# A change to a kernel

A Trainium2 kernel in raw Bass. Each change is traced through the code before it is run; then its result is given, and at the end why.

## The inputs

From the reference program:

~~~python
kernel_name = 'mk_decoder_preln_d4_seqx_r8_a9a95b'
~~~

The reference program's inputs, by name, type and shape:

~~~text
x: float32 [8, 256, 128]
ctx_1024: float32 [8, 256, 128]
fside_BxSxS2_0: float32 [8, 256, 256]
mask_BxSxS2_ik1: int32 [8, 256, 256]
mask_Bx1xSxS2_ik1: int32 [8, 1, 256, 256]
L0_attn_Wq: float32 [128, 128]
L0_attn_bq: float32 [128]
L0_attn_Wk: float32 [128, 128]
L0_attn_bk: float32 [128]
L0_attn_Wv: float32 [128, 128]
L0_attn_bv: float32 [128]
L0_attn_Wo: float32 [128, 128]
L0_attn_bo: float32 [128]
L0_attn_token_positions: int32 [256]
L0_xattn_wq_k: float32 [128, 128]
L0_xattn_wq_b: float32 [128]
L0_xattn_wk_k: float32 [128, 128]
L0_xattn_wk_b: float32 [128]
L0_xattn_wv_k: float32 [128, 128]
L0_xattn_wv_b: float32 [128]
L0_xattn_wo_k: float32 [128, 128]
L0_xattn_wo_b: float32 [128]
L0_ffn_centroids: float32 [8, 128]
L0_ffn_w1: float32 [8, 128, 512]
L0_ffn_b1: float32 [8, 512]
L0_ffn_w2: float32 [8, 512, 128]
L0_ffn_b2: float32 [8, 128]
L0_ffn_gamma: float32 [8, 128]
L0_ffn_beta: float32 [8, 128]
L1_attn_W_q: float32 [128, 128]
L1_attn_W_k: float32 [128, 128]
L1_attn_W_v: float32 [128, 128]
L1_attn_W_o: float32 [128, 128]
L1_xattn_WQ: float32 [128, 128]
L1_xattn_bQ: float32 [128]
L1_xattn_WK: float32 [128, 128]
L1_xattn_bK: float32 [128]
L1_xattn_WV: float32 [128, 128]
L1_xattn_bV: float32 [128]
L1_xattn_WO: float32 [128, 128]
L1_xattn_bO: float32 [128]
L1_ffn_w_gate: float32 [128, 8]
L1_ffn_b_gate: float32 [8]
L1_ffn_W1: float32 [8, 128, 512]
L1_ffn_b1: float32 [8, 512]
L1_ffn_W2: float32 [8, 512, 128]
L1_ffn_b2: float32 [8, 128]
L2_attn_norm_weight: float32 [128]
L2_attn_w_qkv: float32 [384, 128]
L2_attn_temperature: float32 [8, 1, 1]
L2_attn_w_out: float32 [128, 128]
L2_xattn_Wq: float32 [128, 128]
L2_xattn_Wk: float32 [128, 128]
L2_xattn_Wv: float32 [128, 128]
L2_ffn_Wr: float32 [8, 128]
L2_ffn_br: float32 [8]
L2_ffn_W1: float32 [8, 512, 128]
L2_ffn_b1: float32 [8, 512]
L2_ffn_W2: float32 [8, 128, 512]
L2_ffn_b2: float32 [8, 128]
L3_attn_W_in: float32 [642, 128]
L3_attn_conv_w: float32 [384, 1, 4]
L3_attn_conv_b: float32 [384]
L3_attn_A_log: float32 [2]
L3_attn_dt_bias: float32 [2]
L3_attn_D_skip: float32 [2]
L3_attn_W_out: float32 [128, 256]
L3_xattn_Wq: float32 [128, 128]
L3_xattn_bq: float32 [128]
L3_xattn_Wk: float32 [128, 128]
L3_xattn_bk: float32 [128]
L3_xattn_Wv: float32 [128, 128]
L3_xattn_bv: float32 [128]
L3_xattn_Wo: float32 [128, 128]
L3_xattn_bo: float32 [128]
L3_ffn_gate: float32 [8, 128]
L3_ffn_corr_bias: float32 [8]
L3_ffn_w1: float32 [8, 64, 64]
L3_ffn_w2: float32 [8, 64, 64]
L3_ffn_fc1_w: float32 [64, 128]
L3_ffn_fc2_w: float32 [128, 64]
L3_ffn_up_w: float32 [512, 128]
L3_ffn_down_w: float32 [128, 512]
~~~

## The kernel

This version passes the check below. Parts that the changes do not touch are left out, as marked.

~~~python
from contextlib import ExitStack
import concourse.bass as bass
import numpy as np
from concourse import mybir
F32 = mybir.dt.float32
BF16 = mybir.dt.bfloat16
I32 = mybir.dt.int32
ALU = mybir.AluOpType
ACT = mybir.ActivationFunctionType
ENGINE = mybir.EngineType
AX = mybir.AxisListType.X
P = 128
B, S, D = 8, 256, 128
NSEQ = 2
NPASS = B // NSEQ
NT = NSEQ * S
T = NT // P
TS = S // P
ALL_TILES = B * TS
H, DH = 16, 8
HP = H // 2
DEPTH = 3
E, F = 8, 512
FC = F // P
BLOCKS = 24
# ... lines 26 to 40 stand in the diff
WEIGHTS["L2a"] = [("L2a_qkv", 3 * P), ("L2a_out", P), ("L2a_norm", 1), ("L2a_temp", 1), ("block_diag", P)]
WEIGHTS["L2x"] = [("L2x_q", P), ("L2x_qs", P), ("L2x_k", P), ("L2x_ks", P), ("L2x_v", P),
# ... lines 43 to 50 left out
    out, at = {}, 0
# ... lines 52 to 58 left out
HOME = {name: k for k, st in enumerate(STAGES) for name, _ in WEIGHTS[st]}
# ... lines 60 to 82 left out
class Step:
    def __init__(self, eng, sem):
        self.eng, self.sem, self.n = eng, sem, 0
    def mark(self, ins):
        self.n += 1
        return ins.then_inc(self.sem, 1)
    def __call__(self, ins):
        self.mark(ins)
        self.eng.wait_ge(self.sem, self.n)
class Core:
    def __init__(self, nc, ctx, dram):
        self.nc, self.dram = nc, dram
        self.sem = {n: ctx.enter_context(nc.semaphore(n)) for n in SEMS}
        sb = lambda name, shape, dt=F32: ctx.enter_context(nc.sbuf_tensor(name, shape, dt))
        self.X = sb("X", [P, B * TS, D])
        self.ctxT = sb("ctxT", [P, B * S])
        self.W = sb("W", [P, width(COMMON)])
        self.stage_W = [sb(f"stage_W{k}", [P, STAGE_COLS]) for k in range(2)]
# ... lines 101 to 107 stand in the diff
        self.PS = ctx.enter_context(nc.psum_tensor("PS", [P, 8, 512], F32))
    def buffers(self, stack):
        st = STAGES[self.at]
        return lambda name, shape, dt=F32: stack.enter_context(self.nc.sbuf_tensor(f"{st}_{name}", shape, dt))
    def w(self, name, rows=P):
        a, b = COLS[name]
        src = self.W if name in dict(COMMON) else self.stage_W[HOME[name] % 2]
        return src[0:rows, a:b]
def load_next_weights(core, sp):
    if core.at + 1 < len(STAGES):
        st = STAGES[core.at + 1]
# ... lines 119 to 123 left out
def end_pass(core, eng, go):
    eng.drain().then_inc(core.sem["iter_done"], 1)
    eng.wait_ge(core.sem[go], 1)
    eng.sem_clear(core.sem[go])
# ... lines 128 to 133 left out
def ln_buffers(core, c, tiles=T, turned=True):
    sb = core.buffers(c)
    return dict(st=sb("ln_st", [P, tiles, 6]), mv=sb("ln_mv_", [P, 2, tiles, 2]), lnv=sb("ln_lnv", [P, 2, tiles]),
                r0=sb("ln_r0_", [P, 2, tiles]), sq=sb("ln_sq", [P, 2, tiles]), w=sb("ln_w", [P, 2, tiles]),
                r=sb("ln_r", [P, 2, tiles]), xn=sb("xn", [P, tiles, D]),
                xT=sb("xT", [P, tiles * P]) if turned else None)
def tokens_of(core, it):
    return core.X[:, bass.ds(it * T, T), :]
def dve_norm_stats(core, dve, step, L, src, n, tiles, slot=0, rms=False, eps=EPS):
# ... lines 143 to 146 left out
    dve.wait_ge(s["dve_step"], step.n)
    for t in range(tiles):
        step.mark(v.bn_aggr(mv[:, t, :], L["st"][:, t, :]))
    dve.wait_ge(s["dve_step"], step.n)
# ... lines 151 to 154 left out
def dve_norm_apply(core, dve, step, L, src, dst, ready, n, tiles, slot=0, rms=False):
# ... lines 156 to 163 left out
    for t in range(tiles):
        r = L["r"][:, slot, t:t + 1]
        ops = (r, None, ALU.mult) if rms else (mv[:, t, 0:1], r, ALU.subtract, ALU.mult)
        v.tensor_scalar(dst[:, t, :], src(t), *ops).then_inc(ready, 1)
def dve_layernorm(core, dve, step, L, src, dst, ready, n=0, rms=False, eps=EPS, tiles=T):
    dve_norm_stats(core, dve, step, L, src, n, tiles, n, rms, eps)
    dve_norm_apply(core, dve, step, L, src, dst, ready, n, tiles, n, rms)
def act_layernorm(core, act, step, L, n=0, slot=None):
# ... lines 172 to 183 left out
def act_copy(core, act, out, src, wait, n, done):
    act.wait_ge(wait, n)
    core.nc.scalar.activation(out, src, ACT.Copy).then_inc(done, 1)
def dve_residual(core, dve, it, add, wait, base=None):
# ... lines 188 to 190 left out
def attention(core, sts):
    nc, s, PS, w = core.nc, core.sem, core.PS, core.w
    ROPE, MASKED, GATED = ("L0a", "L1a"), ("L0x", "L1x"), ("L0x",)
# ... lines 194 to 200 stand in the diff
    any_masked = any(st in MASKED for st in sts)
    any_gated = any(st in GATED for st in sts)
    any_rope = any(st in ROPE for st in sts)
    gated_from = next((i for i, (st, b) in enumerate(items) if st in GATED), N)
    xb_from = next((i for i, (st, b) in enumerate(items) if st != "L1a"), N)
    hi_from = next((i for i, (st, b) in enumerate(items) if st not in ROPE), N)
# ... lines 207 to 216 stand in the diff
        i, r = divmod(n - off, PER)
        return i if r == 0 and 0 <= i < N else None
    def unit(n, off, span=PER):
        i, r = divmod(n - off, PER)
# ... lines 221 to 230 stand in the diff
        lnv, r0, nsq, rstd = sb("lnv", [P, TS]), sb("r0", [P, TS]), sb("nsq", [P, TS]), sb("rstd", [P, TS])
        xn = sb("xn", [P, TS, D])
# ... lines 233 to 245 stand in the diff
        rden = sb("rden", [P, TS * H])
        A, attT = sb("A", [P, TS, D]), sb("attT", [P, S])
        Xb = sb("Xb", [P, TS, D])
        if any_masked:
            msk = sb("msk", [P, 2, TS, S], I32)
# ... lines 251 to 258 stand in the diff
        set_up = core.n_setup + (4 if any_gated else 3)
        core.n_setup = set_up
        image = {n: core.dram[n + "_image"] for n in "qk"}
# ... lines 262 to 267 stand in the diff
                load_next_weights(core, sp)
                if sts[0] == "L1a":
                    load_ffn(core, sp, "L1")
                sp.wait_ge(s["image_set"], 16 * 6)
                def parts_out(i, what, ready):
                    sp.wait_ge(s[ready], i + 1)
                    if i >= 2:
                        sp.wait_ge(s[f"{what}_stack{(i - 2) % DEPTH}"], 32 * ((i - 2) // DEPTH + 1))
# ... lines 276 to 282 left out
                    for slot, n, src in runs:
                        sp.dma_start(out[:, slot:slot + n, :], src).then_inc(s[f"{what}_image{i % 2}"], 16)
                def stack_in(i, what):
                    buf = i % DEPTH
                    sp.wait_ge(s[f"{what}_image{i % 2}"], 48 * (i // 2 + 1))
                    for par in range(2):
                        rows = image[what][i % 2].rearrange("s (r d p) t -> r s d (p t)", r=2, d=DH)[par]
                        to = Kst[64 * par:64 * par + 64, buf] if what == "k" else Qm[64 * par:64 * par + 64, buf, par]
                        sp.dma_start(to.rearrange("p h t -> p (h t)"), rows).then_inc(s[f"{what}_stack{buf}"], 16)
                for n in SLOTS:
# ... lines 293 to 307 left out
                    i = at(n, GATE_IN)
                    if i is not None and items[i][0] in GATED:
# ... lines 310 to 320 stand in the diff
                        if i == 0:
                            sp.wait_ge(s["setup"], set_up)
                        stack_in(i, "k")
                        stack_in(i, "q")
                    i = at(n, MAX_IN)
# ... lines 326 to 340 left out
            def _(pool):
                g = nc.gpsimd
# ... lines 343 to 350 stand in the diff
                    step(g.tensor_tensor(nsq[:, :], nsq[:, :], var[:, :], ALU.mult))
# ... lines 352 to 355 left out
                    for t in range(TS):
# ... lines 357 to 382 stand in the diff
                    m = i - masked_from
                    pool.wait_ge(s["mask_in"], 32 * (m + 1))
                    if m >= DEPTH:
                        pool.wait_ge(s["st_psum"], PER * (i - DEPTH + 1))
                    ops = (0.0, -BIG, ALU.is_equal, ALU.mult) if st == "L1x" else (2.0 ** 31, -2.0 ** 31, ALU.mult, ALU.add)
                    for k in range(2):
                        ins = g.tensor_scalar(neg[:, i % DEPTH, k], msk[:, k], *ops)
                    ins.then_inc(s["neg_ready"], 1)
                def gate(i, v):
# ... lines 392 to 406 stand in the diff
                        cut_max(i)
                    i = at(n, NORM)
# ... lines 409 to 419 stand in the diff
                    i = at(n, XB)
# ... lines 421 to 430 left out
            def _(pe):
# ... lines 432 to 435 left out
                def bank_empty(n, bank):
                    off, sem = max((o for o in emptied if f_bank(o[0]) == bank and before(n, o[0])),
                                   key=lambda o: PER * (before(n, o[0]) - 1) + o[0], default=(None, None))
                    if sem:
                        pe.wait_ge(s[sem], before(n, off))
# ... lines 441 to 446 left out
                def project(i, bank, n, what):
# ... lines 448 to 453 left out
                    src = xT[:, i % DEPTH] if st in ROPE or what == "q" else ctxT(b)
                    ins = mm(PS[:, bank, 0:S], w(f"{st}_w{what}"), src, start=True, stop=True, **free)
                    if st in ROPE:
                        ins = mm(PS[:, bank, S:2 * S], w(f"{st}_w{what}s"), src, start=False, stop=True, **free)
                    ins.then_inc(s[what + "_psum"], 1)
                def project_v(i, bank, n):
                    st, b = items[i]
# ... lines 461 to 468 stand in the diff
                    bank_empty(n, bank)
                    for t in range(TS):
                        ins = tr(PS[:, bank, t * 64:t * 64 + 64].bitcast(BF16),
# ... lines 472 to 483 stand in the diff
                    bank_empty(n, bank)
# ... lines 485 to 496 left out
                def scores(i, u):
                    st, b = items[i]
                    buf, hp, tt = i % DEPTH, u // 2, u % 2
                    if u == 0:
                        pe.wait_ge(s[f"k_stack{buf}"], 32 * (i // DEPTH + 1))
                        pe.wait_ge(s[f"q_stack{buf}"], 32 * (i // DEPTH + 1))
                        if st in MASKED:
                            pe.wait_ge(s["neg_ready"], i - masked_from + 1)
                    if PER * i + u >= 2:
                        pe.wait_ge(s["s_max"], PER * i + u - 1)
                    causal = st in ROPE
                    nk = (tt + 1) * P if causal else S
                    bank = S_BANK + tt
# ... lines 510 to 526 stand in the diff
                        pe.wait_ge(s["p_ready"], PER * i + v - 1)
                    causal = st in ROPE
                    q0 = kt * P if causal else 0
                    nq = S - q0
                    o = PS[:, T_BANK + v % 2, 0:2 * nq].rearrange("p (a q) -> p a q", a=2)
# ... lines 532 to 535 left out
                    if st in MASKED:
                        ins = mm(o, core.ident_b[:, :], neg[:, buf, 1, kt].unsqueeze(1).broadcast_to([P, 2, S]),
                                 start=False, stop=True, **free)
                    ins.then_inc(s["st_psum"], 1)
# ... lines 540 to 568 stand in the diff
                    if i is not None:
                        scores(i, u)
                    i, v = unit(n, TLAG)
# ... lines 572 to 579 stand in the diff
                    i = at(n, K)
                    if i is not None:
                        project(i, f_bank(K), n, "k")
# ... lines 583 to 602 left out
            def _(act):
                a = nc.scalar.activation
                def first_part(i, what, bank):
# ... lines 606 to 608 left out
                    if i > 0:
                        act.wait_ge(s[f"{what}_image{(i - 1) % 2}"], 48 * ((i - 1) // 2 + 1))
                    a(part[what][:, 0, :], PS[:, bank, 0:S], ACT.Identity, bias=w(f"{st}_b{what}"))\
                        .then_inc(s[what + "_hi"], 1)
                def exponentials(i, v):
                    st, b = items[i]
# ... lines 615 to 622 stand in the diff
                    i, v = unit(n, TLAG)
# ... lines 624 to 638 left out
                    if i is not None:
                        act.wait_ge(s["xT_psum"], i + 1)
                        if i >= DEPTH:
                            act.wait_ge(s["v_psum"], i - DEPTH + 1)
                        a(xT[:, i % DEPTH], PS[:, f_bank(XT), 0:S], ACT.Copy).then_inc(s["xT_ready"], 1)
# ... lines 644 to 650 left out
                    if i is not None:
# ... lines 652 to 654 left out
                        a(mT[:, :], PS[:, f_bank(MT), 0:P].bitcast(BF16), ACT.Copy).then_inc(s["mT_ready"], 1)
                    i = at(n, AT + 1)
                    if i is not None:
                        act.wait_ge(s["aT_psum"], i + 1)
# ... lines 659 to 678 stand in the diff
                    dve.wait_ge(s[what + "_psum"], i + 1)
                    if i > 0:
                        dve.wait_ge(s[what + "_parts"], i)
# ... lines 682 to 684 left out
                    ins.then_inc(s[what + "_read"], 1)
                def take_rest(i, what, bank):
# ... lines 687 to 689 left out
                    if i > 0:
                        dve.wait_ge(s[what + "_parts"], i)
                    v.scalar_tensor_tensor(rest[what][:, :], PS[:, bank, 0:S], w(f"{st}_b{what}"), part[what][:, 0, :],
                                           ALU.add, ALU.subtract).then_inc(s[what + "_read"], 1)
                def take_v(i, bank):
# ... lines 695 to 733 stand in the diff
                        st, b = items[i]
# ... lines 735 to 749 left out
                    i = at(n, VAR)
# ... lines 751 to 756 stand in the diff
                    i = at(n, K + 2)
                    if i is not None and items[i][0] not in ROPE:
                        take_rest(i, "k", f_bank(K))
                    i = at(n, Q + 1)
                    if i is not None and items[i][0] in ROPE:
                        rotate(i, "q", f_bank(Q))
# ... lines 763 to 768 stand in the diff
                    i = at(n, SEL + 1)
                    if i is not None:
                        dve.wait_ge(s["heads_psum"], i + 1)
                        v.reciprocal(rden[:, :].unsqueeze(2), heads()[:, :, DH:DH + 1]).then_inc(s["den_done"], 1)
# ... lines 773 to 790 left out
def experts(core, st):
    nc, s, PS, w = core.nc, core.sem, core.PS, core.w
# ... lines 793 to 797 left out
    TT = ALL_TILES
    LOOPS = 2
    NB = BLOCKS // LOOPS
    STORE = NB // 3
    H_BANK, T_BANK, Y_BANK = 0, 2, 4
    with ExitStack() as c:
        sb = core.buffers(c)
# ... lines 805 to 807 left out
        mx, mc, gain = (sb(n, [P, TT]) for n in ("mx", "mc", "gain"))
        PAD = TT // 2
# ... lines 810 to 826 left out
        with nc.Block() as block:
            @block.sync
            def _(sp):
# ... lines 830 to 832 left out
                for q in range(BLOCKS // 4):
                    part = slice(4 * q, 4 * q + 4)
                    sp.dma_start(xs[:, part, :], rows[:, part, :]).then_inc(s[f"sorted_in{q}"], 16)
                out = core.dram["sorted_out"].rearrange("(b p) d -> p b d", p=P)
                with sp.Fori(0, LOOPS) as it:
                    for q in range(NB // STORE):
                        sp.wait_ge(s["y_ready"], STORE * (q + 1))
                        part = bass.ds(it * NB + q * STORE, STORE)
                        sp.dma_start(out[:, part, :], xs[:, part, :]).then_inc(s["y_out"], 16)
# ... lines 842 to 863 left out
            def _(pe):
# ... lines 865 to 879 left out
                mm(PS[:, 5, 0:TT * E], w("ones"), flat, start=True, stop=True, **free).then_inc(s["cum_psum"], 1)
# ... lines 881 to 921 left out
            def _(act):
# ... lines 923 to 932 left out
                if st == "L0f":
                    act.wait_ge(s["gexp_in"], 1)
                    a(gain[:, :], mx[:, :], ACT.Exp, scale=-1.0).then_inc(s["gexp_out"], 1)
# ... lines 936 to 957 left out
            def _(dve):
# ... lines 959 to 978 left out
                step(v.tensor_tensor(sc[:, :, :], eq[:, :, :], bt(w("countdown")), ALU.mult))
# ... lines 980 to 1032 left out
                with dve.Fori(0, LOOPS) as it:
# ... lines 1034 to 1036 left out
                    for j in range(NB + 2):
                        if j < NB:
                            if j >= 2:
                                dve.wait_ge(s["z_psum"], j - 1)
                            src = xsT[:, bass.ds((it * NB + j) * P, P)]
# ... lines 1042 to 1070 left out
def channel_attention(core):
    nc, s, PS, w = core.nc, core.sem, core.PS, core.w
    with ExitStack() as c:
        sb = core.buffers(c)
# ... lines 1075 to 1077 left out
        junk = sb("junk", [P, S])
# ... lines 1079 to 1212 left out
def retention(core):
    nc, s, PS, w = core.nc, core.sem, core.PS, core.w
    with ExitStack() as c:
        sb = core.buffers(c)
        L = ln_buffers(core, c, ALL_TILES)
        t1, t2, rot = (sb(n, [P, 2, NT]) for n in ("t1", "t2", "rot"))
# ... lines 1219 to 1221 left out
        with nc.Block() as block:
# ... lines 1223 to 1235 left out
            def _(pe):
# ... lines 1237 to 1245 left out
                with pe.Fori(0, NPASS) as it:
                    part = bass.ds(it * NT, NT)
# ... lines 1248 to 1252 left out
                    for b in range(NSEQ):
                        q0 = b * S
# ... lines 1255 to 1304 left out
def state_space(core):
    nc, s, PS, w = core.nc, core.sem, core.PS, core.w
    NH = 2
    PAD = TAPS - 1
    QW = S + P
    with ExitStack() as c:
        sb = core.buffers(c)
# ... lines 1312 to 1333 left out
        with nc.Block() as block:
# ... lines 1335 to 1358 left out
            def _(pe):
# ... lines 1360 to 1363 left out
                for t in range(ALL_TILES):
                    pe.wait_ge(s["xT_ready"], t // 4 + 1)
                    q0 = PAD + (t % TS) * P
# ... lines 1367 to 1370 left out
                with pe.Fori(0, NPASS) as it:
# ... lines 1372 to 1401 left out
                    for b in range(NSEQ):
                        q0 = b * S
# ... lines 1404 to 1523 left out
def latent_experts(core):
    nc, s, PS, w = core.nc, core.sem, core.PS, core.w
    NR = 4
    NK = NR + 4
    RING = 3
    with ExitStack() as c:
        sb = core.buffers(c)
# ... lines 1531 to 1534 left out
        mx, mc = sb("mx", [P, ALL_TILES]), sb("mc", [P, ALL_TILES])
# ... lines 1536 to 1541 left out
        with nc.Block() as block:
# ... lines 1543 to 1556 left out
            def _(pe):
# ... lines 1558 to 1571 left out
                with pe.Fori(0, NPASS) as it:
                    part = bass.ds(it * NT, NT)
# ... lines 1574 to 1584 left out
                    for i, k in enumerate(ORDER):
                        if i >= RING:
                            pe.wait_ge(s["h_raw"], i - RING + 1)
# ... lines 1588 to 1611 left out
            def _(act):
# ... lines 1613 to 1619 left out
                act.wait_ge(s["setup"], core.n_setup)
# ... lines 1621 to 1624 left out
                with act.Fori(0, NPASS) as it:
                    act_copy(core, act, lat[:, :], PS[:, 4, :], s["a_out"], 1, s["a_in"])
                    for i, k in enumerate(ORDER):
                        act.wait_ge(s["z_psum"], i + 1)
                        if i >= RING:
                            act.wait_ge(s["h_ready"], i - RING + 1)
                        a(hs[:, i % RING, :], PS[:, i % RING, :], ACT.Relu).then_inc(s["h_raw"], 1)
# ... lines 1632 to 1635 left out
            def _(dve):
# ... lines 1637 to 1639 left out
                def hidden(dve, i):
                    k = ORDER[i]
                    dve.wait_ge(s["h_raw"], i + 1)
                    if i >= RING:
                        dve.wait_ge(s["h_used"], i - RING + 1)
# ... lines 1645 to 1656 left out
                    step(v.tensor_tensor(sc[:, :, :], eq[:, :, :], bt(w("countdown")), ALU.mult))
# ... lines 1658 to 1672 left out
                dve.wait_ge(s["dve_step"], step.n)
# ... lines 1674 to 1686 left out
                v.tensor_tensor(wt[:, :, :], oh[:, :, :], bc(mx[:, :]), ALU.mult).then_inc(s["gate_mask"], 1)
# ... lines 1688 to 1694 left out
def start(core):
    nc, s, PS, w = core.nc, core.sem, core.PS, core.w
    with ExitStack() as c:
        ctx_tok = c.enter_context(nc.sbuf_tensor("ctx_tok_", [P, B * TS, D], F32))
        zeros = c.enter_context(nc.sbuf_tensor("zeros", [P, D], F32))
        still = c.enter_context(nc.sbuf_tensor("still", [P, 2, S], BF16))
        with nc.Block() as block:
            @block.sync
            def _(sp):
# ... lines 1704 to 1709 left out
                sp.dma_start(core.dram["sorted_in"].rearrange("(b p) d -> p b d", p=P),
                             zeros[:, :].unsqueeze(1).broadcast_to([P, BLOCKS, D])).then_inc(s["rows_zero"], 16)
# ... lines 1712 to 1722 left out
            def _(pool):
                nc.gpsimd.memset(zeros[:, :], 0.0).then_inc(s["rows_zero"], 1)
# ... lines 1725 to 1741 left out
            def _(dve):
# ... lines 1743 to 1749 stand in the diff
    nc, s = core.nc, core.sem
# ... lines 1751 to 1757 left out
        core = Core(nc, ctx, dram)
        start(core)
        for core.at, st in enumerate(STAGES):
# ... lines 1761 to 1771 left out
def tables():
# ... lines 1773 to 1776 left out
    t["neg_q"] = np.where(c > r, f(-BIG), f(0))
    t["neg_k"] = np.where(r > c, f(-BIG), f(0))
    t["block_diag"] = np.where(r // 16 == c // 16, f(0), f(-BIG))
    t["pick_pairs"] = np.zeros((P, E, 64), f)
# ... lines 1781 to 1790 stand in the diff
    ang = (np.arange(S, dtype=f)[None, :] * inv[d // 2][:, None]).astype(f)
    t["rope_cos"] = np.cos(ang).astype(f)
    t["rope_sin"] = np.where(d[:, None] % 2 == 0, -np.sin(ang), np.sin(ang)).astype(f)
    ch = np.arange(P)
    half = D // 2
# ... lines 1796 to 1808 left out
def lay_out(i):
    f = np.float32
    a = {k: np.asarray(v) for k, v in i.items()}
    col = dict(tables())
# ... lines 1813 to 1819 left out
    spread = lambda x: np.broadcast_to(x.reshape(1, -1), (P, x.size))
# ... lines 1821 to 1834 left out
    for st, (wq, bq, wk, bk, wv, bv, wo, bo) in att.items():
# ... lines 1836 to 1843 stand in the diff
    col["L1_gate"], col["L1_gate_bias"] = a["L1_ffn_w_gate"], spread(a["L1_ffn_b_gate"])
    col["L1_b1"], col["L1_b2"] = chunked(a["L1_ffn_b1"]), spread(a["L1_ffn_b2"])
    col["L2_gate"], col["L2_gate_bias"] = a["L2_ffn_Wr"].T, spread(a["L2_ffn_br"])
    col["L2_b1"], col["L2_b2"] = chunked(a["L2_ffn_b1"]), spread(a["L2_ffn_b2"])
# ... lines 1848 to 1889 left out
def kernel(**inputs):
# ... lines 1891 to 1894 left out
    dram = {n: nc.dram_tensor(n, a.shape, mybir.dt.from_np(a.dtype), kind="ExternalInput").ap()
            for n, a in arrays.items()}
    dram["out"] = nc.dram_tensor("out", (B * S, D), F32, kind="ExternalOutput").ap()
    for n in "qk":
        dram[f"{n}_image"] = nc.dram_tensor(f"{n}_image", (2, SLOTS_OF_STACK, P, S), BF16, kind="Internal").ap()
    for n in ("sorted_in", "sorted_out"):
        dram[n] = nc.dram_tensor(n, (BLOCKS * P, D), F32, kind="Internal").ap()
# ... lines 1902 to 1904 left out
~~~

## The check

Each version is built for the chip and then run in the instruction-level simulator with its race detector on. The run must end, and the outputs must be finite and agree with the reference within bounds. A version can fail by a data race, a semaphore race, a deadlock, NaN or inf, wrong values, a read of memory that it has not written, or a refusal by the build. The simulator fills memory that was never written with NaN and refuses most reads of bytes that still belong to an earlier tile.

## Change 1, to the kernel above

~~~diff
--- before.py
+++ after.py
@@ -26,15 +26,16 @@
 TAPS = 4
 EPS = 1e-5
 BIG = 2.0 ** 100
+LOWEST = -3.0e38
 SLOTS_OF_STACK = 8
 NMAX = 3
 ATTN = ("L0a", "L0x", "L1a", "L1x", "L3x")
 STAGES = ("L0a", "L0x", "L0f", "L1a", "L1x", "L1f", "L2a", "L2x", "L2f", "L3a", "L3x", "L3f")
 COMMON = [("ident", P), ("neg_q", P), ("neg_k", P), ("rope_cos", S), ("rope_sin", S), ("tri", P), ("ones", P),
-          ("countdown", E), ("numbers", BLOCKS), ("pick_heads", 36)]
+          ("countdown", E), ("numbers", BLOCKS), ("pick_heads", 72)]
 WEIGHTS = {st: [(f"{st}_{n}", k) for n, k in (
     ("wq", P), ("wqs", P), ("wk", P), ("wks", P), ("wv", P), ("wo", P),
-    ("bq", 1), ("bqs", 1), ("bk", 1), ("bks", 1), ("bv", P), ("bo", P))] for st in ATTN}
+    ("bq", 1), ("bqs", 1), ("bk", 1), ("bks", 1), ("bv", 2 * P), ("bo", P))] for st in ATTN}
 WEIGHTS["L0f"] = [("L0_gate", E), ("L0_b1", E * FC), ("L0_b2", E * P), ("L0_gamma", E), ("L0_beta", E)]
 WEIGHTS["L1f"] = [("L1_gate", E), ("L1_gate_bias", E), ("L1_b1", E * FC), ("L1_b2", E * P)]
 WEIGHTS["L2f"] = [("L2_gate", E), ("L2_gate_bias", E), ("L2_b1", E * FC), ("L2_b2", E * P)]
@@ -101,7 +102,7 @@
         self.at = 0
         self.ffn = [sb(f"ffn_w{n}_", [P, E * F]) for n in (1, 2)]
         self.ident_b = sb("ident_b", [P, P], BF16)
-        self.neg_q = sb("neg_q", [P, P], BF16)
+        self.causal_q = sb("causal_q", [P, S], BF16)
         self.neg_k = sb("neg_k", [P, P], BF16)
         self.n_experts = 0
         self.n_setup = 0
@@ -194,7 +195,8 @@
     SCALE = float(1.0 / np.sqrt(np.float32(DH)))
     NG = H // 4
     PER = 16
-    RING = 6
+    RING, GATED_RING = 8, 6
+    EARLY = 2
     items = [(st, b) for st in sts for b in range(B)]
     N = len(items)
     S_BANK, T_BANK, O_BANK, F_BANK = 0, 2, 4, 6
@@ -207,10 +209,10 @@
     masked_from = next((i for i, (st, b) in enumerate(items) if st in MASKED), N)
     STATS, AGGR, VAR, LN, EXP, NORM = -48, -47, -46, -45, -44, -43
     XT, K, Q, V, MT, SEL, AT, Y = -38, -34, -28, 8, 18, 44, 48, 54
-    K_CUT, Q_CUT, K_OUT, Q_OUT, STACK_IN, MAX_CUT, MAX_IN = -31, -25, -27, -21, -8, 16, 20
+    K_CUT, Q_CUT, K_OUT, Q_OUT, STACK_IN, FIRST_STACK_IN, MAX_CUT, MAX_IN = -31, -25, -27, -21, -8, -20, 16, 20
     MASK_IN, NEG, GATE_IN, XB = -23, -7, 4, 45
     TLAG = 24
-    PV_LAG = TLAG + 4
+    PV_LAG = TLAG + 6
     SLOTS = range(STATS, PER * (N - 1) + Y + 2)
     f_bank = lambda off: F_BANK + (off // 2) % 2
     def at(n, off):
@@ -221,10 +223,11 @@
         return (i, r) if 0 <= i < N else (None, 0)
     def before(n, off):
         return max(0, min(N, (n - off - 1) // PER + 1))
-    def gates_dve(i, v):
-        return 12 * (i - gated_from) + sum(1 for x in range(v + 1) if x % 4 != 3)
-    def gates_pool(i, v):
-        return 4 * (i - gated_from) + (v + 1) // 4
+    on_pool = lambda v: v % 8 in (1, 3, 5, 6, 7)
+    def gates(i, v, pool):
+        return (10 if pool else 6) * (i - gated_from) + sum(1 for x in range(v + 1) if on_pool(x) == pool)
+    def stack_slot(i):
+        return PER * i + (FIRST_STACK_IN if i < DEPTH else STACK_IN)
     with ExitStack() as c:
         sb = core.buffers(c)
         st6, mv, var = sb("st6", [P, TS, 6]), sb("mv", [P, TS, 2]), sb("var", [P, TS])
@@ -233,13 +236,14 @@
         xT = sb("xT", [P, DEPTH, S])
         Qm = sb("Qm", [P, DEPTH, 2, HP, S], BF16)
         Kst = sb("Kst", [P, DEPTH, HP, S], BF16)
-        vaug = sb("vaug", [P, DEPTH, TS, H, 32])
+        vaug = sb("vaug", [P, DEPTH, 2, TS, HP, 32])
         Pr = sb("Pr", [P, RING, 2 * S])
-        Osb = sb("Osb", [P, NG, S])
+        Osb = sb("Osb", [P, 2, S])
         part = {n: sb(f"{n}part", [P, 3, S], BF16) for n in "qk"}
         rest = {n: sb(f"{n}rest", [P, S]) for n in "qk"}
         rot = {n: sb(f"{n}rot", [P, 3, S]) for n in "qk"} if any_rope else None
-        mx = sb("mx", [P, TS, 2, HP])
+        mx = sb("mx", [P, 2, TS, 2, HP])
+        junk = sb("junk", [P, 2, 2, S], BF16)
         mrest = sb("mrest", [P, TS, 2, HP])
         mpart = sb("mpart", [P, TS, 2, DH, HP], BF16)
         mT = sb("mT", [P, S], BF16)
@@ -251,8 +255,8 @@
             neg = sb("neg", [P, DEPTH, 2, TS, S], BF16)
         if any_gated:
             G = sb("G", [P, DEPTH, TS, S])
-            PG = sb("PG", [P, RING, 2 * S])
-            den = sb("den", [P, 32])
+            PG = sb("PG", [P, GATED_RING, 2 * S])
+            den = sb("den", [P, 2, 32])
         tile = lambda b, t: core.X[:, b * TS + t, :]
         ctxT = lambda b: core.ctxT[:, b * S:(b + 1) * S]
         second = B if len(sts) == 2 else None
@@ -262,6 +266,17 @@
         def stage_weights_here(eng, i):
             if i == second:
                 eng.wait_ge(s["stage_w"], 16 * (core.at + 2))
+        def cut(eng, ops, step, i, st, what):
+            hi, mid, lo = (part[what][:, k, :] for k in range(3))
+            eng.wait_ge(s[what + "_read"], i + 1)
+            if st in ROPE:
+                step(ops.tensor_tensor(rot[what][:, 2, :], rot[what][:, 0, :], rot[what][:, 1, :], ALU.add))
+                if i > 0:
+                    eng.wait_ge(s[f"{what}_image{(i - 1) % 2}"], 48 * ((i - 1) // 2 + 1))
+                step(ops.tensor_copy(hi, rot[what][:, 2, :]))
+                step(ops.tensor_tensor(rest[what][:, :], rot[what][:, 2, :], hi, ALU.subtract))
+            step(ops.tensor_copy(mid, rest[what][:, :]))
+            ops.tensor_tensor(lo, rest[what][:, :], mid, ALU.subtract).then_inc(s[what + "_parts"], 1)
         with nc.Block() as block:
             @block.sync
             def _(sp):
@@ -310,11 +325,11 @@
                         st, b = items[i]
                         m = i - gated_from
                         if m >= DEPTH:
-                            sp.wait_ge(s["pg_dve"], 12 * (m - DEPTH + 1))
-                            sp.wait_ge(s["pg_pool"], 4 * (m - DEPTH + 1))
+                            sp.wait_ge(s["pg_dve"], gates(i - DEPTH, PER - 1, False))
+                            sp.wait_ge(s["pg_pool"], gates(i - DEPTH, PER - 1, True))
                         sp.dma_start(G[:, i % DEPTH], core.dram["gate_prob"][b].rearrange("(t p) k -> p t k", p=P))\
                             .then_inc(s[f"gate_in{m % DEPTH}"], 16)
-                    i = at(n, STACK_IN)
+                    i = next((j for j in range(N) if stack_slot(j) == n), None)
                     if i is not None:
                         if i >= DEPTH:
                             sp.wait_ge(s["st_psum"], PER * (i - DEPTH + 1))
@@ -343,8 +358,10 @@
                 step = Step(pool, s["pool_step"])
                 g.memset(mpart[:, :, :, NMAX:DH, :], 0.0).then_inc(s["setup"], 1)
                 if any_gated:
-                    step(g.tensor_scalar(den[:, :], w("ones")[:, 0:32], 0.0, None, ALU.mult))
-                    g.memset(den[:, DH:DH + 1], 1.0).then_inc(s["setup"], 1)
+                    step(g.tensor_scalar(den[:, :, :].rearrange("p s r -> p (s r)"), w("ones")[:, 0:64], 0.0, None, ALU.mult))
+                    for half in range(2):
+                        ins = g.memset(den[:, half, 16 * half + DH:16 * half + DH + 1], 1.0)
+                    ins.then_inc(s["setup"], 1)
                 def normalise(i, b):
                     pool.wait_ge(s["ln_r0"], i + 1)
                     step(g.tensor_tensor(nsq[:, :], r0[:, :], r0[:, :], ALU.mult))
@@ -357,26 +374,14 @@
                         ins = g.tensor_scalar(xn[:, t, :], tile(b, t), mv[:, t, 0:1], rstd[:, t:t + 1],
                                               ALU.subtract, ALU.mult)
                     ins.then_inc(s["xn_ready"], 1)
-                def cut(i, st, what):
-                    hi, mid, lo = (part[what][:, k, :] for k in range(3))
-                    if st in ROPE:
-                        pool.wait_ge(s[what + "_read"], i + 1)
-                        step(g.tensor_tensor(rot[what][:, 2, :], rot[what][:, 0, :], rot[what][:, 1, :], ALU.add))
-                        if i > 0:
-                            pool.wait_ge(s[f"{what}_image{(i - 1) % 2}"], 48 * ((i - 1) // 2 + 1))
-                        step(g.tensor_copy(hi, rot[what][:, 2, :]))
-                        step(g.tensor_tensor(rest[what][:, :], rot[what][:, 2, :], hi, ALU.subtract))
-                    else:
-                        pool.wait_ge(s[what + "_read"], i + 1)
-                    step(g.tensor_copy(mid, rest[what][:, :]))
-                    g.tensor_tensor(lo, rest[what][:, :], mid, ALU.subtract).then_inc(s[what + "_parts"], 1)
                 def cut_max(i):
                     pool.wait_ge(s["s_max"], PER * (i + 1))
                     if i > 0:
                         pool.wait_ge(s["mT_psum"], i)
                     hi, mid, lo = (mpart[:, :, :, k, :] for k in range(NMAX))
-                    step(g.tensor_copy(hi, mx[:, :, :, :]))
-                    step(g.tensor_tensor(mrest[:, :, :, :], mx[:, :, :, :], hi, ALU.subtract))
+                    top = mx[:, i % 2]
+                    step(g.tensor_copy(hi, top))
+                    step(g.tensor_tensor(mrest[:, :, :, :], top, hi, ALU.subtract))
                     step(g.tensor_copy(mid, mrest[:, :, :, :]))
                     g.tensor_tensor(lo, mrest[:, :, :, :], mid, ALU.subtract).then_inc(s["m_parts"], 1)
                 def masks(i, st):
@@ -392,15 +397,14 @@
                     V_ = PER * i + v
                     pool.wait_ge(s[f"gate_in{(i - gated_from) % DEPTH}"], 16 * ((i - gated_from) // DEPTH + 1))
                     pool.wait_ge(s["p_ready"], V_ + 1)
-                    pool.wait_ge(s["pv_done"], (V_ - RING) // 2 + 1)
-                    r = V_ % RING
-                    g.tensor_tensor(PG[:, r, :].rearrange("p (h q) -> p h q", h=2),
-                                    Pr[:, r, :].rearrange("p (h q) -> p h q", h=2),
-                                    G[:, i % DEPTH, (v % 4) // 2, :].unsqueeze(1).broadcast_to([P, 2, S]), ALU.mult)\
+                    pool.wait_ge(s["pv_done"], (V_ - GATED_RING) // 4 + 1)
+                    g.tensor_tensor(PG[:, V_ % GATED_RING, :].rearrange("p (h q) -> p h q", h=2),
+                                    Pr[:, V_ % RING, :].rearrange("p (h q) -> p h q", h=2),
+                                    G[:, i % DEPTH, v // 4 % 2, :].unsqueeze(1).broadcast_to([P, 2, S]), ALU.mult)\
                         .then_inc(s["pg_pool"], 1)
                 for n in SLOTS:
                     i, v = unit(n, TLAG + 1)
-                    if i is not None and items[i][0] in GATED and v % 4 == 3:
+                    if i is not None and items[i][0] in GATED and on_pool(v):
                         gate(i, v)
                     i = at(n, MAX_CUT)
                     if i is not None:
@@ -409,11 +413,11 @@
                     if i is not None:
                         normalise(i, items[i][1])
                     i = at(n, K_CUT)
-                    if i is not None:
-                        cut(i, items[i][0], "k")
+                    if i is not None and i >= EARLY:
+                        cut(pool, g, step, i, items[i][0], "k")
                     i = at(n, Q_CUT)
-                    if i is not None:
-                        cut(i, items[i][0], "q")
+                    if i is not None and i >= EARLY:
+                        cut(pool, g, step, i, items[i][0], "q")
                     i = at(n, NEG)
                     if i is not None and items[i][0] in MASKED:
                         masks(i, items[i][0])
@@ -461,8 +465,8 @@
                     bank_empty(n, bank)
                     src = xT[:, i % DEPTH] if st in ROPE else ctxT(b)
                     for t in range(TS):
-                        ins = mm(PS[:, bank, t * P:(t + 1) * P], src[:, t * P:(t + 1) * P], w(f"{st}_wv"),
-                                 start=(t == 0), stop=True, **free)
+                        o = PS[:, bank, 0:S].rearrange("p (a t c) -> p a t c", a=2, t=TS)[:, :, t, :]
+                        ins = mm(o, src[:, t * P:(t + 1) * P], w(f"{st}_wv"), start=(t == 0), stop=True, **free)
                     ins.then_inc(s["v_psum"], 1)
                 def turn_max(i, bank, n):
                     pe.wait_ge(s["m_parts"], i + 1)
@@ -472,12 +476,12 @@
                                  mpart[:, t].rearrange("p r c h -> p (r c h)"), core.ident_b[:, :])
                     ins.then_inc(s["mT_psum"], 1)
                 def pick_heads(i, bank, n):
-                    pe.wait_ge(s["o_out"], NG * (i + 1))
+                    pe.wait_ge(s["o_out"], 2 * (i + 1))
                     bank_empty(n, bank)
                     for t in range(TS):
-                        for g in range(NG):
-                            at_ = (t * NG + g) * 36
-                            ins = mm(PS[:, bank, at_:at_ + 36], Osb[:, g, t * P:(t + 1) * P], w("pick_heads"),
+                        for g in range(2):
+                            at_ = (t * 2 + g) * 72
+                            ins = mm(PS[:, bank, at_:at_ + 72], Osb[:, g, t * P:(t + 1) * P], w("pick_heads"),
                                      start=(t == 0 and g == 0), stop=True, **free)
                     ins.then_inc(s["heads_psum"], 1)
                 def turn_attended(i, bank, n):
@@ -510,17 +514,10 @@
                     for par in range(2):
                         ins = mm(PS[:, bank, par * nk:(par + 1) * nk], Qm[:, buf, par, hp, tt * P:(tt + 1) * P],
                                  Kst[:, buf, hp, 0:nk], start=(par == 0), stop=True, **free)
-                    o = PS[:, bank, 0:2 * nk].rearrange("p (a k) -> p a k", a=2)
-                    if causal:
-                        ins = mm(o[:, :, tt * P:tt * P + P], core.ident_b[:, :],
-                                 core.neg_q[:, :].unsqueeze(1).broadcast_to([P, 2, P]), start=False, stop=True, **free)
-                    if st in MASKED:
-                        ins = mm(o, core.ident_b[:, :], neg[:, buf, 0, tt].unsqueeze(1).broadcast_to([P, 2, S]),
-                                 start=False, stop=True, **free)
                     ins.then_inc(s["s_psum"], 1)
                 def keyed_scores(i, v):
                     st, b = items[i]
-                    buf, hp, kt = i % DEPTH, 2 * (v // 4) + v % 2, (v % 4) // 2
+                    buf, hp, kt = i % DEPTH, 4 * (v // 8) + v % 4, v // 4 % 2
                     if v == 0:
                         pe.wait_ge(s[f"max_in{i % 2}"], 32 * (i // 2 + 1))
                     if PER * i + v >= 2:
@@ -540,29 +537,29 @@
                 def times_v(i, x):
                     st, b = items[i]
                     buf, g, kt = i % DEPTH, x // 2, x % 2
-                    pe.wait_ge(s["p_ready"], PER * i + 2 * x + 2)
+                    pe.wait_ge(s["p_ready"], PER * i + 4 * x + 4)
                     if st in GATED:
-                        pe.wait_ge(s["pg_dve"], gates_dve(i, 2 * x + 1))
-                        if i > gated_from or x > 0:
-                            pe.wait_ge(s["pg_pool"], gates_pool(i, 2 * x + 1))
+                        pe.wait_ge(s["pg_dve"], gates(i, 4 * x + 3, False))
+                        pe.wait_ge(s["pg_pool"], gates(i, 4 * x + 3, True))
                     if x == 0:
                         pe.wait_ge(s["v_ready"], i + 1)
                         if i == 0:
                             pe.wait_ge(s["setup"], set_up)
-                    if kt == 0 and NG * i + g >= 2:
-                        pe.wait_ge(s["o_out"], NG * i + g - 1)
+                    if kt == 0 and i > 0:
+                        pe.wait_ge(s["o_out"], 2 * i + g - 1)
                     q0 = kt * P if st in ROPE else 0
                     nq = S - q0
-                    for j in range(4):
-                        r, par = (PER * i + 2 * x + j // 2) % RING, j % 2
-                        o = PS[32 * j:32 * j + 32, O_BANK + g % 2, q0:S]
-                        probs = Pr[:, r, par * nq:(par + 1) * nq]
+                    for h in range(8):
+                        V_, half, j, par = PER * i + 4 * x + h // 2, h // 4, h % 4, h % 2
+                        o = PS[32 * j:32 * j + 32, O_BANK + g, q0:S]
+                        probs = Pr[:, V_ % RING, par * nq:(par + 1) * nq]
+                        heads_v = vaug[:, buf, half, kt, 4 * g + j, :]
+                        opening = kt == 0 and half == 0
                         if st in GATED:
-                            ins = mm(o, vaug[:, buf, kt, 4 * g + j, :], PG[:, r, par * nq:(par + 1) * nq],
-                                     start=(kt == 0), stop=True, **free)
-                            ins = mm(o, den[:, :], probs, start=False, stop=True, **free)
+                            ins = mm(o, heads_v, PG[:, V_ % GATED_RING, par * nq:(par + 1) * nq], start=opening, stop=True, **free)
+                            ins = mm(o, den[:, half, :], probs, start=False, stop=True, **free)
                         else:
-                            ins = mm(o, vaug[:, buf, kt, 4 * g + j, :], probs, start=(kt == 0), stop=True, **free)
+                            ins = mm(o, heads_v, probs, start=opening, stop=True, **free)
                     ins.then_inc(s["pv_done"], 1)
                 for n in SLOTS:
                     i, u = unit(n, 0)
@@ -572,8 +569,8 @@
                     if i is not None:
                         keyed_scores(i, v)
                     i, x = unit(n, PV_LAG)
-                    if i is not None and x % 2 == 0:
-                        times_v(i, x // 2)
+                    if i is not None and x % 4 == 0:
+                        times_v(i, x // 4)
                     i = at(n, XT)
                     if i is not None:
                         turn_norm(i, f_bank(XT), n)
@@ -615,8 +612,8 @@
                     V_ = PER * i + v
                     act.wait_ge(s["st_psum"], V_ + 1)
                     if V_ >= RING:
-                        act.wait_ge(s["pv_done"], (V_ - RING) // 2 + 1)
-                    nq = S - (v % 4) // 2 * P if st in ROPE else S
+                        act.wait_ge(s["pv_done"], (V_ - RING) // 4 + 1)
+                    nq = S - v // 4 % 2 * P if st in ROPE else S
                     a(Pr[:, V_ % RING, 0:2 * nq], PS[:, T_BANK + v % 2, 0:2 * nq], ACT.Exp, scale=SCALE)\
                         .then_inc(s["p_ready"], 1)
                 for n in SLOTS:
@@ -659,20 +656,18 @@
                         if i > 0:
                             act.wait_ge(s["y_psum"], i)
                         a(attT[:, :], PS[:, f_bank(AT), 0:S], ACT.Copy).then_inc(s["aT_ready"], 1)
-                    i, x = unit(n, PV_LAG + 3)
-                    if i is not None and x % 4 == 0:
-                        g = x // 4
-                        act.wait_ge(s["pv_done"], 2 * NG * i + 2 * g + 2)
+                    i, x = unit(n, PV_LAG + 5)
+                    if i is not None and x % 8 == 0:
+                        g = x // 8
+                        act.wait_ge(s["pv_done"], 4 * i + 2 * g + 2)
                         if i > 0:
                             act.wait_ge(s["heads_psum"], i)
-                        a(Osb[:, g, :], PS[:, O_BANK + g % 2, 0:S], ACT.Copy).then_inc(s["o_out"], 1)
+                        a(Osb[:, g, :], PS[:, O_BANK + g, 0:S], ACT.Copy).then_inc(s["o_out"], 1)
                 end_pass(core, act, "go_act")
             @block.vector
             def _(dve):
                 v = nc.vector
-                v.memset(Qm[0:64, :, 1], 0.0)
-                v.memset(Qm[64:P, :, 0], 0.0).then_inc(s["setup"], 1)
-                v.memset(vaug[:, :, :, :, DH + 1:32], 0.0).then_inc(s["setup"], 1)
+                step = Step(dve, s["dve_step"])
                 def rotate(i, what, bank):
                     st, b = items[i]
                     stage_weights_here(dve, i)
@@ -695,39 +690,50 @@
                     st, b = items[i]
                     buf = i % DEPTH
                     if i >= DEPTH:
-                        dve.wait_ge(s["pv_done"], 2 * NG * (i - DEPTH + 1))
+                        dve.wait_ge(s["pv_done"], 4 * (i - DEPTH + 1))
+                    halves = vaug[:, buf].rearrange("p a t h r -> p a (t h) r")
                     if i < DEPTH or items[i - DEPTH][0] != st:
-                        v.memset(vaug[:, buf, :, :, DH:DH + 1], 0.0 if st in GATED else 1.0)
+                        for half in range(2):
+                            v.memset(halves[:, half, :, 16 * half + DH:16 * half + DH + 1], 0.0 if st in GATED else 1.0)
                     dve.wait_ge(s["v_psum"], i + 1)
-                    v.tensor_tensor(vaug[:, buf, :, :, 0:DH],
-                                    PS[:, bank, 0:S].rearrange("p (t h d) -> p t h d", t=TS, h=H),
-                                    w(f"{st}_bv").rearrange("p (h d) -> p h d", h=H).unsqueeze(1)
-                                    .broadcast_to([P, TS, H, DH]), ALU.add).then_inc(s["v_ready"], 1)
+                    for half in range(2):
+                        cols = slice(half * P, (half + 1) * P)
+                        ins = v.tensor_tensor(halves[:, half, :, 16 * half:16 * half + DH],
+                                              PS[:, bank, cols].rearrange("p (x d) -> p x d", d=DH),
+                                              w(f"{st}_bv")[:, cols].rearrange("p (x d) -> p x d", d=DH), ALU.add)
+                    ins.then_inc(s["v_ready"], 1)
                 def row_max(i, u):
                     dve.wait_ge(s["s_psum"], PER * i + u + 1)
-                    if u == 0 and i > 0:
-                        dve.wait_ge(s["m_parts"], i)
+                    if u == 0 and i >= 2:
+                        dve.wait_ge(s["m_parts"], i - 1)
+                    st, b = items[i]
                     hp, tt = u // 2, u % 2
-                    nk = (tt + 1) * P if items[i][0] in ROPE else S
-                    v.tensor_reduce(mx[:, tt, :, hp:hp + 1], PS[:, S_BANK + tt, 0:2 * nk].rearrange("p (a k) -> p a k", a=2),
-                                    AX, ALU.max).then_inc(s["s_max"], 1)
+                    nk = (tt + 1) * P if st in ROPE else S
+                    scored = PS[:, S_BANK + tt, 0:2 * nk].rearrange("p (a k) -> p a k", a=2)
+                    if st in ROPE or st in MASKED:
+                        off = core.causal_q[:, S - nk:S] if st in ROPE else neg[:, i % DEPTH, 0, tt]
+                        for par in range(2):
+                            ins = v.tensor_tensor_reduce(junk[:, tt, par, 0:nk], scored[:, par], off, 1.0, LOWEST, ALU.add, ALU.max,
+                                                         mx[:, i % 2, tt, par, hp:hp + 1])
+                    else:
+                        ins = v.tensor_reduce(mx[:, i % 2, tt, :, hp:hp + 1], scored, AX, ALU.max)
+                    ins.then_inc(s["s_max"], 1)
                 def gate(i, u):
                     V_ = PER * i + u
                     dve.wait_ge(s[f"gate_in{(i - gated_from) % DEPTH}"], 16 * ((i - gated_from) // DEPTH + 1))
                     dve.wait_ge(s["p_ready"], V_ + 1)
-                    dve.wait_ge(s["pv_done"], (V_ - RING) // 2 + 1)
-                    r = V_ % RING
-                    v.tensor_tensor(PG[:, r, :].rearrange("p (h q) -> p h q", h=2),
-                                    Pr[:, r, :].rearrange("p (h q) -> p h q", h=2),
-                                    G[:, i % DEPTH, (u % 4) // 2, :].unsqueeze(1).broadcast_to([P, 2, S]), ALU.mult)\
+                    dve.wait_ge(s["pv_done"], (V_ - GATED_RING) // 4 + 1)
+                    v.tensor_tensor(PG[:, V_ % GATED_RING, :].rearrange("p (h q) -> p h q", h=2),
+                                    Pr[:, V_ % RING, :].rearrange("p (h q) -> p h q", h=2),
+                                    G[:, i % DEPTH, u // 4 % 2, :].unsqueeze(1).broadcast_to([P, 2, S]), ALU.mult)\
                         .then_inc(s["pg_dve"], 1)
-                heads = lambda: PS[:, f_bank(SEL), 0:TS * NG * 36].rearrange("p (x r) -> p x r", r=DH + 1)
+                heads = lambda: PS[:, f_bank(SEL), 0:TS * 2 * 72].rearrange("p (x r) -> p x r", r=DH + 1)
                 for n in SLOTS:
                     i, u = unit(n, 0)
                     if i is not None:
                         row_max(i, u)
                     i, u = unit(n, TLAG + 1)
-                    if i is not None and items[i][0] in GATED and u % 4 != 3:
+                    if i is not None and items[i][0] in GATED and not on_pool(u):
                         gate(i, u)
                     i = at(n, STATS)
                     if i is not None:
@@ -751,6 +757,11 @@
                     if i is not None:
                         dve.wait_ge(s["ln_sum"], i + 1)
                         v.tensor_scalar(var[:, :], mv[:, :, 1], EPS, None, ALU.add).then_inc(s["ln_var"], 1)
+                    if n == VAR + 1:
+                        v.memset(Qm[0:64, :, 1], 0.0)
+                        v.memset(Qm[64:P, :, 0], 0.0).then_inc(s["setup"], 1)
+                    if n == K + 3:
+                        v.memset(vaug[:, :, :, :, :, :], 0.0).then_inc(s["setup"], 1)
                     i = at(n, K + 1)
                     if i is not None and items[i][0] in ROPE:
                         rotate(i, "k", f_bank(K))
@@ -763,6 +774,12 @@
                     i = at(n, Q + 2)
                     if i is not None and items[i][0] not in ROPE:
                         take_rest(i, "q", f_bank(Q))
+                    i = at(n, K_CUT)
+                    if i is not None and i < EARLY:
+                        cut(dve, v, step, i, items[i][0], "k")
+                    i = at(n, Q_CUT)
+                    if i is not None and i < EARLY:
+                        cut(dve, v, step, i, items[i][0], "q")
                     i = at(n, V + 1)
                     if i is not None:
                         take_v(i, f_bank(V))
@@ -1743,7 +1760,8 @@
                 v = nc.vector
                 dve.wait_ge(s["w_in"], 16)
                 v.tensor_copy(core.ident_b[:, :], w("ident"))
-                v.tensor_copy(core.neg_q[:, :], w("neg_q"))
+                v.memset(core.causal_q[:, 0:P], 0.0)
+                v.tensor_copy(core.causal_q[:, P:S], w("neg_q"))
                 v.tensor_copy(core.neg_k[:, :], w("neg_k")).then_inc(s["ctx_done"], 1)
                 dve.wait_ge(s["ctx_done"], 5)
 def finish(core):
@@ -1781,10 +1799,11 @@
     t["pick_pairs"][np.arange(E), np.arange(E), :] = 1
     t["pick_pairs"] = t["pick_pairs"].reshape(P, E * 64)
     t["numbers"] = np.tile(np.arange(BLOCKS, dtype=f), (P, 1))
-    t["pick_heads"] = np.zeros((P, 4, DH + 1), f)
-    for j in range(4):
-        t["pick_heads"][32 * j + np.arange(DH + 1), j, np.arange(DH + 1)] = 1
-    t["pick_heads"] = t["pick_heads"].reshape(P, 36)
+    t["pick_heads"] = np.zeros((P, 2, 4, DH + 1), f)
+    for half in range(2):
+        for j in range(4):
+            t["pick_heads"][32 * j + 16 * half + np.arange(DH + 1), half, j, np.arange(DH + 1)] = 1
+    t["pick_heads"] = t["pick_heads"].reshape(P, 72)
     t["countdown"] = np.tile(np.arange(E, 0, -1, dtype=f), (P, 1))
     d = np.arange(P) % 64 // DH
     inv = f(1) / np.power(f(10000), np.arange(0, DH, 2, dtype=f) / f(DH))
@@ -1836,8 +1855,10 @@
         for n, wt, b in (("q", wq, bq), ("k", wk, bk)):
             col[f"{st}_w{n}"], col[f"{st}_w{n}s"] = stack_order(wt), stack_order(wt, True)
             col[f"{st}_b{n}"], col[f"{st}_b{n}s"] = stack_order(b)[:, None], stack_order(b, True)[:, None]
-        col[f"{st}_wv"], col[f"{st}_wo"] = wv, wo
-        col[f"{st}_bv"], col[f"{st}_bo"] = spread(bv), spread(bo)
+        halves = lambda x: x.reshape(x.shape[:-1] + (2, 2, 4 * DH)).swapaxes(-3, -2).reshape(x.shape[:-1] + (2, 8 * DH))
+        col[f"{st}_wv"], col[f"{st}_wo"] = halves(wv).reshape(P, P), wo
+        col[f"{st}_bv"] = spread(np.stack([halves(bv)] * TS, axis=1))
+        col[f"{st}_bo"] = spread(bo)
     chunked = lambda b: b.reshape(E, FC, P).transpose(2, 0, 1).reshape(P, E * FC)
     col["L0_gate"], col["L0_b1"], col["L0_b2"] = a["L0_ffn_centroids"].T, chunked(a["L0_ffn_b1"]), spread(a["L0_ffn_b2"])
     col["L0_gamma"], col["L0_beta"] = a["L0_ffn_gamma"].T, a["L0_ffn_beta"].T
~~~

### Trace

1. Inventory, in diff order.
- Constants: `LOWEST`, `pick_heads` 72 wide, `bv` 2*P wide. `causal_q` [P,256] BF16 replaces `neg_q`.
- Rings: Pr 8 slots, PG 6. `EARLY = 2`, `FIRST_STACK_IN = -20`, `PV_LAG = 30`, and `gates` and `stack_slot` are added.
- Buffers: `vaug` gains a half axis, `Osb` has 2 slots, `mx` is doubled, `junk` is new, `den` has 2 halves.
- `cut` is shared by Pool and DVE. SP's gate waits and stack slots change.
- PE: the V output layout, `pick_heads`, scores without mask matmuls, the unit-to-head map, `times_v` per 4 units (banks 4, 5).
- ACT: waits and `o_out`. DVE: late memsets, `take_v`, `row_max` with the mask, `gate`.
- Host: the `pick_heads`, `wv` and `bv` layouts.

2. Does the unit map agree everywhere? `hp = 4 * (v // 8) + v % 4`, `kt = v // 4 % 2`. `times_v` has x = v//4, g = x//2, kt = x%2, and reads units 4x..4x+3. At x=0, h=5: unit 2, hp 2, par 1, head 5, half 1, j 1. At x=3, h=7: unit 15, hp 7, par 1, head 15, g 1. So head = 8g+4half+j. ACT and both gates use the same kt. Consistent.

3. V layout. `halves` turns columns (g, half, 32) into (half, g, 32). Projection writes column 128a+64t+c. `take_v` reads 128 columns of one half as x = 8t+4g+j and writes `halves[:, half, :, 16*half:16*half+DH]`, shape [P,16,8]. The bias stack is (half, t, 64), 256 columns, matching `bv` 2*P. The output is [P,2,64] against a moving [P,128]: both 128 elements. The Trainium skill does not say that a builder demands equal ranks; this remains a small risk.

4. Accumulation. Half 0 occupies rows 32j+0..8 and half 1 rows 32j+16..24; the remaining `vaug` columns are zero. `opening = kt == 0 and half == 0` starts once in each quadrant j. The skill's PSUM page puts the cleared region at bank × written quadrants, so the starts for j=0..3 do not disturb each other, and half 1 and kt 1 add. For ROPE, kt=1 addresses columns 128:256, already written by kt=0. `den[:, half]` has its one at 16half+8. `pick_heads` selects rows 32j+16half+r into (half,j,r). The offset (2t+g)*72 makes 288 columns, viewed as 32 groups of 9 = 16t+head. The values line up.

5. Pr ring. ACT at V_=8 waits `pv_done` 1, and `times_v` 0 read slots 0..3. V_=12 waits 2, which covers slots 4..7. V_=255 waits 62, covering units 244..247; slot 7 was last used by 247. PG: V_=6 waits 1; V_=10 waits 2, and slot 4 was read by x=1. With items starting at 8, V_=128 uses slot 2, last holder 122 if gated, and waits 31. Covered.

6. Can the gates block? `times_v(k)` is at slot 30+4k and needs gate 4k+3 at slot 28+4k. Gate V is at slot 25+V and needs `times_v((V-6)//4)`, at most slot 24+V. No cycle. Counts: `on_pool` takes 5 of 8, so 10 and 6 per item, equal to `gates`. At x=0 both targets are 2. The removed guard `i > gated_from or x > 0` is unnecessary, since pool gates v=1,3.

7. O banks. (i,g=0) waits `o_out` 2i-1, produced by (i-1,0); g=1 waits 2i, produced by (i-1,1). ACT at slot 35 waits 4i+2 from slot 34, and at slot 43 waits 4i+4 from slot 42. `pick_heads` at 44 waits 2(i+1). Osb reuse waits `heads_psum` i. While ACT reads bank 4, PE writes bank 5. Closed.

8. `cut` on two engines: can increments of `k_parts` mix? DVE produces 1 and 2, Pool 3 onward. Pool's first cut waits `k_read` 3, and DVE's rotation or remainder for item 2 waits `dve.wait_ge(s[what + "_parts"], i)` = 2 first. Ordered, rot, rest and part alike. On DVE, item 0 k cut is at slot -31 after rotate at -33 or take_rest at -32, with a wait on `k_read`. Each internal RAW goes through `step`. Item 1 at slot -15 needs image 0, which SP starts at -27. `dve_step` must be zero at entry; its clearing lines are left out.

9. Stack slots: -20, -4, 12, then 40, 56: distinct. Q_OUT slots are -21, -5, 11, each before its stack. SP at -20 waits `set_up`; DVE memsets fall at -45 and -31, before its slot -25 q cut. The four increments in the gated case are mpart, den, Qm, vaug. No cycle appears.

10. Vaug overlap: full zero memset, then ones and V. By DVE slot 9, `row_max` has waited `s_psum`, PE scored after stacks, and SP issued them after `setup`. So the zeroing is complete. Reuse waits `pv_done` 4(i-2).

11. Row maximum. `causal_q[:, S - nk:S]` is neg_q for tt=0 and zeros+neg_q for tt=1; the start block writes both parts. `neg` reads by DVE: PE waits `neg_ready` before scores and DVE waits `s_psum`; Pool's rewrite waits `st_psum`, downstream of all row maxima of that item. The inputs are one PSUM and one SBUF tensor, within the skill's one-PSUM-input rule. `junk[tt]` is rewritten two units later, after PE waited `s_max`. -2^100 exceeds LOWEST, so no infinity. `mx[i%2]` waits `m_parts` i-1, which is cut_max(i-2) done. Output dtype BF16 is discarded; the maximum goes to F32.

12. Space: Pr +4096, Osb -2048, junk +2048, mx and den +256, causal_q +256, W +144, stage_W up to about +1024 bytes: under 6 KiB. Printed buffers come to roughly 192 KiB against 208; the unseen ones are few.

13. Weighing. No fault follows from the printed lines. The riskiest accesses are the DVE read of `neg`, closed by PE's `neg_ready` wait before `s_psum`, and the shared `k_parts`/`q_parts`, closed by DVE's `_parts` wait before `_read`. Residual risk is in builder acceptance of `tensor_tensor_reduce` and the [P,2,64] output. A pass is expected.

Verdict before the run: it passes the check (chance of passing: 79 in 100).

### Result

The version passed the check. It also gave the right result on a Trainium2 chip.

## Why change 1 passed

A near version failed with a data race:

~~~text
RaceCondition: Single-core race (core 0)
WRITE(L0a_junk) without proper synchronization with prior op WRITE(L0a_junk) which is DVE instruction #53, but this WRITE is only synchronized with DVE instructions through #49.
Prior Instruction I-5767 : DVE TENSOR_TENSOR_REDUCE_ADD_MAX wait:S[s_psum]>=1 out=[dt.bfloat16@L0a_junk_set:[[256, 128], [1, 128]], dt.float32@L0a_mx_set:[[64, 128], [1, 1]]] in=[dt.float32@PS_set:[[4096, 128], [1, 128]], dt.bfloat16@causal_q_set+128:[[256, 128], [1, 128]], -300000000000000000000000000000000000000, 1] isa_opcode=174 verify=True op_name=TENSOR_TENSOR_REDUCE_ADD_MAX rd1_en=True subdim=0 shape=CustomDveShape.TTSS imm2=0.0 row=1 perf_max=0 stateful=False 
[cut]
~~~

From that version to this one:

~~~diff
--- before.py
+++ after.py
@@ -244,5 +244,5 @@
         rot = {n: sb(f"{n}rot", [P, 3, S]) for n in "qk"} if any_rope else None
         mx = sb("mx", [P, 2, TS, 2, HP])
-        junk = sb("junk", [P, S], BF16)
+        junk = sb("junk", [P, 2, 2, S], BF16)
         mrest = sb("mrest", [P, TS, 2, HP])
         mpart = sb("mpart", [P, TS, 2, DH, HP], BF16)
@@ -714,5 +714,5 @@
                         off = core.causal_q[:, S - nk:S] if st in ROPE else neg[:, i % DEPTH, 0, tt]
                         for par in range(2):
-                            ins = v.tensor_tensor_reduce(junk[:, 0:nk], scored[:, par], off, 1.0, LOWEST, ALU.add, ALU.max,
+                            ins = v.tensor_tensor_reduce(junk[:, tt, par, 0:nk], scored[:, par], off, 1.0, LOWEST, ALU.add, ALU.max,
                                                          mx[:, i % 2, tt, par, hp:hp + 1])
                     else:
~~~

The easiest place to break is the throwaway output of the masked row maximum. For each unit, `for par in range(2):` issues two `tensor_tensor_reduce` instructions on DVE with no wait between them. Only the second carries `s_max`.

This version writes `junk[:, tt, par, 0:nk]`, so the two instructions have separate bytes. The near version wrote `junk[:, 0:nk]` for both. Its message gives a WRITE against a prior WRITE of `L0a_junk`. The prior is DVE #53, waiting `s_psum>=1` and reading `causal_q` at +128, which is unit 0, tt=0. The later write is synchronised only through #49. It is not named, and is likely the par=1 instruction of the same unit.

The rule comes from the message: two writes to the same bytes on DVE need a synchronisation between them, and program order on DVE does not count.

Reuse of one `(tt, par)` slot comes two units later. Before scoring unit u, PE runs `pe.wait_ge(s["s_max"], PER * i + u - 1)`, which needs the row maximum of unit u-2. `row_max` then waits `s_psum` for unit u. That chain orders the rewrite. The `tt` axis separates adjacent units, for which it gives no such order.

The passing version also ran correctly on the chip. The near version on a chip: not run.

The trace in hindsight. Step 11 decided it, but incompletely: it closed the reuse of `junk[tt]` "two units later, after PE waited s_max", and did not mention that two back-to-back writes of one unit are kept apart only by `par`. That is the fault of the near version. The recounts hold: waits 1, 2 and 62 on the 8-slot ring; 1, 2 and 31 on the 6-slot ring; 10 and 6 gates per item; at most 5,776 bytes of growth, since the 1,024 for `stage_W` is an upper bound. The result settles the doubts about `tensor_tensor_reduce` and the [P,2,64] output in step 3. Step 8 left the clearing of `dve_step` to unprinted lines, and step 12's 192 KiB rests partly on unprinted lines.

To carry over. When a reduction on DVE gains a discarded full-width output, check that output like any other write: back-to-back instructions need separate bytes, a wait or an explicit drain, and each reused slot needs a semaphore chain back to its last writer or an explicit drain after it.
